# A change to a kernel

A Trainium2 kernel in raw Bass. Each change is traced through the code before it is run; then its result is given, and at the end why.

## The inputs

From the reference program:

~~~python
kernel_name = 'mk_adaln_ffn_d1_seqx_r4_ede8f9'
_drawn_inputs = setup_inputs
def setup_inputs(seed: int=0):
    np.random.seed(seed)
    _w = jnp.asarray
    def _rec_inputs():
        import jax
        import jax.numpy as jnp
        _rk = jax.random.key(seed)
        x = -0.000125 + 0.9999 * jax.random.normal(jax.random.fold_in(_rk, 1), (32, 256, 256), jnp.float32)
        _lenS = 256 - jax.random.randint(jax.random.fold_in(_rk, 7), (32,), 0, max(1, 256 // 4) + 1, jnp.int32)
        _lenS2 = 256 - jax.random.randint(jax.random.fold_in(_rk, 8), (32,), 0, max(1, 256 // 4) + 1, jnp.int32)
        cond_1024 = 0.00513981 + 1.0024 * jax.random.normal(jax.random.fold_in(_rk, 11), (32, 256), jnp.float32)
        return (x, cond_1024)
    x, cond_1024 = _rec_inputs()
    def _L0_cond_setup():
        import jax, jax.numpy as jnp
        import numpy as np
        IN_FEATURES = 256
        OUT_FEATURES = 256
        BATCH = 32
        SEQ = 256
        EPS = 1e-08
        key = jax.random.key(seed)
        k1, k2, k3 = jax.random.split(key, 3)
        Efou = jax.random.normal(k1, (BATCH, SEQ, IN_FEATURES), dtype=jnp.float32)
        y = jax.random.normal(k2, (BATCH, IN_FEATURES), dtype=jnp.float32)
        weight = jax.random.normal(k3, (IN_FEATURES, OUT_FEATURES), dtype=jnp.float32)
        return {'Efou': Efou, 'y': y, 'weight': weight}
    _L0_cond_all = _L0_cond_setup()
    _L0_cond_in = {k: v for k, v in _L0_cond_all.items() if k in ('weight',)}
    del _L0_cond_all
    def _L0_ffn_setup():
        import jax, jax.numpy as jnp
        import numpy as np
        B, S, D = (4, 512, 256)
        EXP = 4
        H = EXP * D
        E = 8
        TOP_K = 2
        key = jax.random.key(seed)
        ks = jax.random.split(key, 8)
        scale1 = 1.0 / np.sqrt(D)
        scale2 = 1.0 / np.sqrt(H)
        x = jax.random.normal(ks[0], (B, S, D), dtype=jnp.float32)
        W1 = jax.random.uniform(ks[1], (E, D, H), jnp.float32, -scale1, scale1)
        b1 = jax.random.uniform(ks[2], (E, H), jnp.float32, -scale1, scale1)
        W2 = jax.random.uniform(ks[3], (E, H, D), jnp.float32, -scale2, scale2)
        b2 = jax.random.uniform(ks[4], (E, D), jnp.float32, -scale2, scale2)
        Wr = jax.random.uniform(ks[5], (D, E), jnp.float32, -scale1, scale1)
        br = jax.random.uniform(ks[6], (E,), jnp.float32, -scale1, scale1)
        return {'input_emb': x, 'W1': W1, 'b1': b1, 'W2': W2, 'b2': b2, 'Wr': Wr, 'br': br}
    _L0_ffn_all = _L0_ffn_setup()
    _L0_ffn_in = {k: v for k, v in _L0_ffn_all.items() if k in ('W1', 'b1', 'W2', 'b2', 'Wr', 'br')}
    del _L0_ffn_all
    return {'x': x, 'cond_1024': cond_1024, 'L0_cond_weight': _L0_cond_in['weight'], 'L0_ffn_W1': _L0_ffn_in['W1'], 'L0_ffn_b1': _L0_ffn_in['b1'], 'L0_ffn_W2': _L0_ffn_in['W2'], 'L0_ffn_b2': _L0_ffn_in['b2'], 'L0_ffn_Wr': _L0_ffn_in['Wr'], 'L0_ffn_br': _L0_ffn_in['br']}
def setup_inputs(seed=0):
    import zlib
    import numpy as np
    out = dict(_drawn_inputs(seed))
    spreads = {}
    factors = {'L0_ffn_b1': 5.447, 'L0_ffn_b2': 4.419}
    for name, (base, spread) in spreads.items():
        noise = np.random.default_rng([zlib.crc32(name.encode()), seed]).standard_normal(out[name].shape)
        drawn = base * np.exp(spread * noise) if base else spread * noise
        out[name] = jnp.asarray(drawn.astype(out[name].dtype))
    for name, factor in factors.items():
        out[name] = (out[name] * factor).astype(out[name].dtype)
    return out
~~~

## The kernel

This version passes the check below. Parts that the changes do not touch are left out, as marked.

~~~python
import concourse.bass as bass
from concourse import mybir
from contextlib import ExitStack
def bass_adaln_moe_ffn(
    nc: bass.Bass,
    x: bass.AP,
    xT: bass.AP,
    condT: bass.AP,
    w: bass.AP,
    wT: bass.AP,
    wr: bass.AP,
    br: bass.AP,
    experts: bass.AP,
    b1: bass.AP,
    b2: bass.AP,
    slot_weight: bass.AP,
    out: bass.AP,
):
    f32 = mybir.dt.float32
    f32r = mybir.dt.float32r
    bf16 = mybir.dt.bfloat16
    i32 = mybir.dt.int32
    ALU = mybir.AluOpType
    ACT = mybir.ActivationFunctionType
    AX = mybir.AxisListType
    ds = bass.ds
    P = 128
    T, D = x.shape
    DC = D // P
    B = condT.shape[2]
    S = T // B
    ST = S // P
    NT = T // P
    E = br.shape[0]
    HC = b1.shape[2]
    NQ = experts.shape[1]
    CQ = HC // NQ
    QW = experts.shape[3]
    W1Q = DC * CQ * P
    TOPK = 2
    Q = (out.shape[0] - T) // P
    TB = Q * P
    MAXB = (TOPK * T + E * (TB - 1)) // TB
    NSC = MAXB * Q
    NJ = -(-T // TB)
    ZW = D + E
    EPS = 1e-8
    LAG = 2
    NHP = 3
    NHX = 4
    HP = 2
    U = 8
    XG = 2
    NS = 4
    NX = 4
    NZ = 3
    GT = U * ST
    NG = NT // GT
    HT = NT // 2
    N_PICK = 17
    FAR = -3.0e38
    NOWHERE = 1024.0
    JW = 2 * E * 2
    TG = P // JW
    NTG = NT // TG
    HG = NTG // 2
    BG = 512 // P
    NSEG = 2 * E
    NJ1 = T // 2 // TB
    N1 = -(-(TOPK * T // 2 - E * (TB - 1)) // TB)
    NSC1 = N1 * Q
    NB_MIN = -(-TOPK * T // TB)
    HOT = 4
    AHOT = 3
    EARLY_ACT = (4,)
    EARLY_POOL = (1, 3, 5)
    LATE_ACT = (8, 9, 12)
    EARLY_DVE = tuple(g for g in range(HG) if g not in EARLY_ACT + EARLY_POOL)
    LATE_DVE = tuple(g for g in range(HG, NTG) if g not in LATE_ACT)
    INIT = 8
    EARLY_COPIES = 3
    z_rows = nc.dram_tensor("z_rows", (T + TB, ZW), f32, kind="Internal").ap()
    d_rows = nc.dram_tensor("d_rows", (B, ZW), f32, kind="Internal").ap()
    ctx = ExitStack()
    with ctx:
        def sb(name, shape, dt, stack=ctx):
            return stack.enter_context(nc.sbuf_tensor(name, shape, dt))
        def sem(name):
            return ctx.enter_context(nc.semaphore(name))
        idx_all = sb("idx_all", [P, NSC + Q], i32)
        idx_early = sb("idx_early", [P, NSC1], i32)
# ... lines 92 to 98 left out
        b1_all = sb("b1_all", [P, E, HC], f32)
        b2_all = sb("b2_all", [P, E, D], f32)
        ident = sb("ident", [P, P], f32)
        ident_r = sb("ident_r", [P, P], f32r)
# ... lines 103 to 109 left out
        raw = [sb(f"raw{k}", [P, QW], f32) for k in range(NQ)]
        w_hi = [sb(f"w_hi{k}", [P, QW], f32r) for k in range(NQ // 2)]
        w_lo = [sb(f"w_lo{k}", [P, QW], f32r) for k in range(NQ // 2)]
        z_row = sb("z_row", [P, Q, ZW], f32)
        r_next = sb("r_next", [P, Q], f32)
        r_cur = sb("r_cur", [P, Q], f32)
        cond_sb = sb("cond_sb", [P, DC, B], f32)
# ... lines 117 to 137 left out
        before = sb("before", [P, P], bf16)
# ... lines 139 to 163 left out
        steps = sb("steps", [P, NJ], f32)
        blocks = sb("blocks", [P, MAXB + 1], f32)
        ended = sb("ended", [P, MAXB + 1], f32)
        row_no = sb("row_no", [P, 1], f32)
        iota_row = sb("iota_row", [P, P], bf16)
        iota_col = sb("iota_col", [P, NSC], f32)
        weight_j = sb("weight_j", [P, NTG], f32)
# ... lines 171 to 175 left out
        work = ExitStack()
        tie_late = sb("tie_late", [P, HT, E], f32, work)
        rest_late = sb("rest_late", [P, HT, E], f32, work)
        rank_late = sb("rank_late", [P, HT, E], f32, work)
        over_late = sb("over_late", [P, 2, TOPK, HT], f32, work)
        col_hot = sb("col_hot", [P, NTG, NSC], bf16, work)
        past_late = sb("past_late", [P, MAXB + 1, NSEG], f32, work)
        work.close()
        z_once = sb("z_once", [P, GT, ZW], f32)
        z_of_group = (z_all[:, GT:2 * GT, :], z_once[:], z_all[:, 0:GT, :], z_all[:, GT:2 * GT, :])
# ... lines 186 to 195 left out
        stage_b = ExitStack()
# ... lines 197 to 199 left out
        h_hi = [sb(f"h_hi{i}", [P, TB], f32r, stage_b) for i in range(NHX)]
        h_lo = [sb(f"h_lo{i}", [P, TB], f32r, stage_b) for i in range(NHX)]
        z_hi = sb("z_hi", [P, DC, TB], f32r, stage_b)
        z_lo = sb("z_lo", [P, DC, TB], f32r, stage_b)
        y = sb("y", [P, Q, D], f32, stage_b)
        b2_r = sb("b2_r", [P, Q, D], f32, stage_b)
        hot = sb("hot", [P, TOPK, HT, 2, E, 2], bf16, stage_b)
        column = [sb(f"column{o}", [P, E, NT], f32, stage_b) for o in range(2)]
        at_first = sb("at_first", [P, E, NT], f32, stage_b)
        col_of = sb("col_of", [P, NT, 2, E, 2], bf16, stage_b)
        row_hot = [sb(f"row_hot{g}", [P, TG, TOPK, P], bf16, stage_b) for g in range(HOT)]
# ... lines 211 to 216 left out
        psum = ctx.enter_context(nc.psum_tensor("psum", [P, 8, 512], f32))
# ... lines 218 to 231 left out
        h_ps = [bank[i] for i in range(HP)]
        y_ps = [bank[NHP + q] for q in range(Q)]
# ... lines 234 to 262 left out
        s_init = sem("s_init")
# ... lines 264 to 281 left out
        s_part = sem("s_part")
# ... lines 283 to 292 left out
        s_idxg = sem("s_idxg")
        s_idxp = sem("s_idxp")
        s_get = sem("s_get")
        s_put = sem("s_put")
        s_zt = sem("s_zt")
        s_zhi = sem("s_zhi")
        s_zlo = sem("s_zlo")
        s_rnext = sem("s_rnext")
# ... lines 301 to 304 left out
        s_hhi = sem("s_hhi")
        s_hlo = sem("s_hlo")
        s_h2 = sem("s_h2")
        s_y = sem("s_y")
        N_CONST = 20
        N_INPUTS = 4
        N_BIAS = 2
        N_EARLY = 2
        N_BLOCKS = 5
        def back(c):
            return NHP if c >= NHP else c + 1 + (HC - 1 - c) % NHP
        def by_tile(a):
            return a.rearrange("p e n -> p n e")
        def blocks_of(eng):
            eng.wait_ge(s_blocks, N_BLOCKS)
            return eng.value_load(n_blocks[0:1, 0:1], min_val=NB_MIN, max_val=MAXB)
        def last_of(eng):
            return eng.value_load(n_blocks[0:1, 1:2], min_val=NB_MIN - 1, max_val=MAXB - 1)
        def row_hot_at(g):
            if g in LATE_DVE:
                n = LATE_DVE.index(g)
                return row_hot[n][:] if n < HOT else row_hot3[n - HOT][:]
            if g in EARLY_DVE:
                return row_hot[EARLY_DVE.index(g)][:]
            if g in EARLY_POOL:
                return row_hot3[EARLY_POOL.index(g)][:]
            return row_hot2[(EARLY_ACT + LATE_ACT).index(g) % AHOT][:]
        def is_early(b):
            return isinstance(b, int) and b < N1
        def expert_of(eng, b):
            if is_early(b):
                eng.wait_ge(s_early, N_EARLY)
                return eng.value_load(early_expert[0:1, b:b + 1], min_val=0, max_val=E - 1)
            if isinstance(b, int):
                eng.wait_ge(s_blocks, N_BLOCKS)
            return eng.value_load(block_expert[0:1, ds(b, 1)], min_val=0, max_val=E - 1)
        def segment_of(eng, b):
            if is_early(b):
                return eng.value_load(early_expert[0:1, b:b + 1], min_val=0, max_val=E - 1)
            return eng.value_load(block_segment[0:1, ds(b, 1)], min_val=0, max_val=NSEG - 1)
        block = ctx.enter_context(nc.Block())
        @block.sync
        def _(sp):
            sp.dma_start(cond_sb[:], condT).then_inc(s_in, 16)
            sp.dma_start(w_sb[:], w.rearrange("(c p) o -> p c o", p=P)).then_inc(s_in, 16)
            sp.dma_start(wT_sb[:], wT.rearrange("(c p) i -> p c i", p=P)).then_inc(s_in, 16)
            sp.dma_start(wr_sb[:], wr.rearrange("(c p) e -> p c e", p=P)).then_inc(s_in, 16)
            for g in range(U // XG):
                sp.dma_start(x_buf[:, g], xT[:, :, g * XG * S:(g + 1) * XG * S]).then_inc(s_x[g], 16)
            def copy_x(i):
                rows = T // INIT
                sp.dma_start(out[ds(i * rows, rows), :], x[ds(i * rows, rows), :]).then_inc(s_init, 16)
            def store_z(g):
                sp.wait_ge(s_pick, (g + 1) * N_PICK)
                sp.dma_start(z_rows[ds(g * GT * P, GT * P), :].rearrange("(n p) z -> p n z", p=P),
                             z_of_group[g]).then_inc(s_zst[g], 16)
            def load_weights(e, k):
                sp.dma_start(raw[k][:], experts[e, k]).then_inc(s_raw[k], 16)
            def load_x(i, g):
                sp.wait_ge(s_xs, ((i - 1) * U + (g + 1) * XG) * DC)
                sp.dma_start(x_buf[:, g], xT[:, :, ds((i * U + g * XG) * S, XG * S)]).then_inc(s_x[g], 16)
# ... lines 366 to 371 left out
            def load_d(i):
                if i >= 2:
                    sp.wait_ge(s_z, (i - 1) * U)
                sp.dma_start(d_rep[:, i % 2].rearrange("p b z -> p (b z)"),
                             d_rows[i * U:(i + 1) * U, :].rearrange("(a b) z -> a (b z)", a=1)
                             .to_broadcast([P, U * ZW])).then_inc(s_drep[i], 16)
# ... lines 378 to 393 left out
            for k in range(NQ):
                load_weights(0, k)
            sp.dma_start(b1_all[:], b1).then_inc(s_expert_bias, 16)
            sp.dma_start(b2_all[:].rearrange("p e d -> p (e d)"),
                         b2.rearrange("(a e) d -> a (e d)", a=1).to_broadcast([P, E * D])).then_inc(s_expert_bias, 16)
            for q in range(Q):
                sp.dma_start(z_rows[T + q * P:T + (q + 1) * P, :], zero[:]).then_inc(s_spare, 16)
            for i in range(1, EARLY_COPIES):
                copy_x(i)
            sp.wait_ge(s_get, 16 * Q)
            for i in range(EARLY_COPIES, INIT):
                copy_x(i)
            sp.wait_ge(s_early, N_EARLY)
            for g in range(1, NSEG):
                if g == E + 1:
                    sp.wait_ge(s_blocks, N_BLOCKS)
                b = sp.value_load(blocks_to[0:1, g - 1:g], min_val=0, max_val=MAXB)
                for k in range(NQ):
                    sp.wait_ge(s_raw[k], g * 16)
                    sp.wait_ge(s_wlo, b * NQ + k + 1)
                    load_weights(g % E, k)
            sp.wait_ge(s_init, INIT * 16)
        @block.gpsimd
        def _(pool):
# ... lines 418 to 447 left out
            def x_lo_of(b):
                pool.wait_ge(s_xhi, b + 1)
                pool.tensor_tensor(out=x_lo[b % NX][:], in0=x_s[b % NS][:], in1=x_hi[b % NX][:].bitcast(f32),
                                   op=ALU.subtract).then_inc(s_xlo, 1)
            def router_columns(b):
                if b >= 2:
                    pool.wait_ge(s_zps, b - 1)
                pool.tensor_copy(w_m[b % 2][:, :, :, D:ZW], m_all[:, :, :, b * E:(b + 1) * E]).then_inc(s_wm, 1)
            for b in range(B):
                x_lo_of(b)
# ... lines 458 to 468 left out
            def fetch(b, index, rows):
                for q in range(Q):
                    pool.indirect_dma_start(
                        out=z_row[:, q, :], out_offset=None, in_=rows,
                        in_offset=bass.IndirectOffsetOnAxis(ap=index[:, b * Q + q:b * Q + q + 1], axis=0)
                    ).then_inc(s_get, 16)
            def rows_written():
                for g in range(2, NG):
                    pool.wait_ge(s_zst[g], 16)
            def gather(b):
                pool.tensor_copy(idx_get[:], idx_all[:, ds(b * Q, Q)]).then_inc(s_idxg, 1)
                pool.wait_ge(s_spare, Q * 16)
                pool.wait_ge(s_idxg, b - 1)
                for q in range(Q):
                    pool.indirect_dma_start(
                        out=z_row[:, q, :], out_offset=None, in_=z_rows,
                        in_offset=bass.IndirectOffsetOnAxis(ap=idx_get[:, q:q + 1], axis=0)).then_inc(s_get, 16)
            def row_free(b):
                pool.wait_ge(s_zt, b + 1)
                pool.wait_ge(s_rnext, b + 1)
            def y_ready(b):
                pool.wait_ge(s_y, (b + 1) * Q)
                pool.wait_ge(s_put, (b + 1) * (16 * Q))
            def put_early(b):
                for q in range(Q):
                    pool.indirect_dma_start(
                        out=out, out_offset=bass.IndirectOffsetOnAxis(ap=idx_early[:, b * Q + q:b * Q + q + 1], axis=0),
                        in_=y[:, q, :], in_offset=None, compute_op=ALU.add).then_inc(s_put, 16)
            def scatter_add(b):
                pool.tensor_copy(idx_put[:], idx_all[:, ds(b * Q, Q)]).then_inc(s_idxp, 1)
                pool.wait_ge(s_init, INIT * 16)
                pool.wait_ge(s_idxp, b + 1)
                for q in range(Q):
                    pool.indirect_dma_start(
                        out=out, out_offset=bass.IndirectOffsetOnAxis(ap=idx_put[:, q:q + 1], axis=0),
                        in_=y[:, q, :], in_offset=None, compute_op=ALU.add).then_inc(s_put, 16)
            pool.memset(idx_get[:], 0).then_inc(s_idxg, N1 - 1)
            pool.memset(idx_put[:], 0).then_inc(s_idxp, N1 - 1)
            pool.wait_ge(s_idxg, N1 - 1)
            pool.wait_ge(s_idxp, N1 - 1)
            pool.wait_ge(s_zst[0], 16)
            pool.wait_ge(s_zst[1], 16)
            pool.wait_ge(s_idx_early, 1)
            fetch(0, idx_early, z_rows[0:T // 2, :])
            for b in range(N1):
                row_free(b)
                if b + 1 < N1:
                    fetch(b + 1, idx_early, z_rows[0:T // 2, :])
                else:
                    pool.wait_ge(s_idx, 2)
                    rows_written()
                    pool.wait_ge(s_spare, Q * 16)
                    fetch(b + 1, idx_all, z_rows)
                if b == 1:
                    pool.wait_ge(s_init, INIT * 16)
                if b >= 1:
                    y_ready(b - 1)
# ... lines 526 to 539 left out
        def _(act):
# ... lines 541 to 543 left out
            def x_s_of(b):
                if b % XG == 0:
                    act.wait_ge(s_x[b % U // XG], (b // U + 1) * 16)
                for c in range(DC):
                    act.activation(x_s[b % NS][:, c, :],
                                   x_buf[:, b % U // XG, c, (b % XG) * S:(b % XG + 1) * S],
                                   ACT.Copy, scale=ys[:, c, b:b + 1]).then_inc(s_xs, 1)
            def x_hi_of(b):
                act.wait_ge(s_xs, (b + 1) * DC)
                act.activation(x_hi[b % NX][:], x_s[b % NS][:], ACT.Copy).then_inc(s_xhi, 1)
# ... lines 554 to 568 left out
            def aways(n, r, g, half):
                if half == 0 and n >= 1:
                    act.wait_ge(s_rowhot2, n)
                for t in range(half * TG // 2, (half + 1) * TG // 2):
                    for k in range(TOPK):
                        act.activation(away[:, t, k, :], iota_row[:], ACT.Abs,
                                       bias=neg_row[:, k, (g - r * HG) * TG + t:(g - r * HG) * TG + t + 1]
                                       ).then_inc(s_away, 1)
            def row_hot_of(n):
                if n >= AHOT:
                    act.wait_ge(s_part, (EARLY_ACT + LATE_ACT)[n - AHOT] + 1)
                act.wait_ge(s_away, (n + 1) * TG * TOPK)
                act.activation(row_hot2[n % AHOT][:], away[:], ACT.Relu, bias=ones[:, 0:1],
                               scale=-1.0).then_inc(s_rowhot2, 1)
            def hot_scaled(r, k):
                act.wait_ge(s_hot, 2 * (r + 1))
                act.activation(hot[:, k, :, 1], hot[:, k, :, 0], ACT.Copy, scale=row_no[:, 0:1]).then_inc(s_hot2, 1)
            def partial_of(g):
                act.wait_ge(s_part, (g // BG + 1) * BG)
                act.activation(partial[:, g * P:(g + 1) * P], part_ps[g // BG][:, (g % BG) * P:(g % BG + 1) * P],
                               ACT.Copy, scale=weight_j[:, g:g + 1]).then_inc(s_psb, 1)
            def col_of_of(r, o, a):
                act.wait_ge(s_column, 2 * r + o + 1)
                tiles = slice(0, NT if r else HT)
                act.activation(col_of[:, tiles, a, :, o], by_tile(column[o][:, :, tiles]), ACT.Copy,
                               bias=float(o)).then_inc(s_colof, 1)
            act.wait_ge(s_bias, N_BIAS * 16)
            act.wait_ge(s_negrow, 1)
# ... lines 597 to 599 left out
                hot_scaled(0, k)
            aways(0, 0, EARLY_ACT[0], 1)
            row_hot_of(0)
            for g in range(BG):
                partial_of(g)
            for o in range(2):
                for a in range(2):
                    col_of_of(0, o, a)
            for g in range(BG, HG):
                partial_of(g)
            def weights_hi(b, k, seg, fresh):
                act.wait_ge(s_raw[k], seg * 16 + 16)
                if not fresh:
                    act.wait_ge(s_h2, (b - 1) * HC + (k + 1) * CQ)
                act.activation(w_hi[k][:], raw[k][:], ACT.Copy).then_inc(s_whi, 1)
            def z_hi_of(b, fresh):
                act.wait_ge(s_zt, b + 1)
                if not fresh:
                    act.wait_ge(s_h1, b * HC)
                for c in range(DC):
                    act.activation(z_hi[:, c, :], zt_ps[c][:, 0:TB], ACT.Copy).then_inc(s_zhi, 1)
            def second_half(b, c):
                if (b, c) == (0, 7):
# ... lines 623 to 628 left out
                                      z_of_group[g]).then_inc(s_zst[g], 16)
                if (b, c) == (5, 6):
                    act.wait_ge(s_negrow, 2)
                    aways(1, 1, LATE_ACT[0], 0)
                if (b, c) == (5, 7):
                    aways(1, 1, LATE_ACT[0], 1)
                if b == 6 and c in (0, 2):
                    hot_scaled(1, c // 2)
                if (b, c) == (6, 3):
                    row_hot_of(1)
                if (b, c) == (6, 6):
                    aways(2, 1, LATE_ACT[1], 0)
                if (b, c) == (6, 7):
                    aways(2, 1, LATE_ACT[1], 1)
                if (b, c) == (7, 3):
                    row_hot_of(2)
                if (b, c) == (7, 6):
                    aways(3, 1, LATE_ACT[2], 0)
                if (b, c) == (7, 7):
                    aways(3, 1, LATE_ACT[2], 1)
                if (b, c) == (8, 3):
                    row_hot_of(3)
                if b in (8, 9) and c in (0, 2):
                    g = HG + (b - 8) * BG + c
                    partial_of(g)
# ... lines 654 to 659 left out
            def block_of_act(b, fresh):
# ... lines 661 to 664 left out
                for c in range(HC):
                    act.wait_ge(s_h1, b * HC + c + 1)
                    if not (fresh and c < NHP):
                        act.wait_ge(s_hlo, b * HC + c + 1 - back(c))
                    act.activation(h[c % NHP][:], h_ps[c % HP][:, 0:TB], ACT.Relu,
                                   bias=b1_all[:, ds(e, 1), c]).then_inc(s_relu, 1)
                    if c == 0:
                        weights_hi(b, 2, seg, fresh)
                    if c == 1:
                        act.wait_ge(s_rcur, b + 1)
                        for q in range(Q):
                            act.activation(b2_r[:, q, :], b2_all[:, ds(e, 1), :].rearrange("p a d -> p (a d)"),
                                           ACT.Copy, scale=r_cur[:, q:q + 1]).then_inc(s_b2r, 1)
                    if c == 2:
                        weights_hi(b, 3, seg, fresh)
# ... lines 680 to 698 left out
        def _(dve):
            done = {}
            def step(ins, s):
                done[s.name] = done.get(s.name, 0) + 1
                ins.then_inc(s, 1)
                dve.wait_ge(s, done[s.name])
# ... lines 705 to 739 left out
            def z_of(b):
                dve.wait_ge(s_zps, b + 1)
                g, u = b // U, b % U
                if u == 0:
                    dve.wait_ge(s_drep[g], 16)
                if b == (NG - 1) * U:
                    dve.wait_ge(s_zst[0], 16)
                dve.tensor_tensor(out=z_of_group[g][:, u * ST:(u + 1) * ST, :], in0=z_ps[b % NZ],
                                  in1=d_rep[:, g % 2, u:u + 1, :].to_broadcast([P, ST, ZW]), op=ALU.mult).then_inc(s_z, 1)
# ... lines 749 to 762 left out
                def over_e(a):
                    return a[:, 0:width].unsqueeze(2).to_broadcast([P, width, E])
# ... lines 765 to 812 left out
            PICK = ((1, 2), (3, 4), (5, 6), (7, 8), (9, 10), (11, 12), (13, 14), (15, 16, 17))
            def last(s):
                dve.wait_ge(s, done[s.name])
            def signal(ins, s):
                done[s.name] = done.get(s.name, 0) + 1
                ins.then_inc(s, 1)
            def by_expert(a, n):
                return a.unsqueeze(2).to_broadcast([P, E, n])
            def position(n, r):
# ... lines 822 to 861 left out
                if n in (10, 11):
                    if r:
                        dve.wait_ge(s_part, HG)
                    o = 11 - n
                    dve.tensor_tensor(out=hot[:, :, :, 0, :, o], in0=picks[:, :, half, :],
# ... lines 867 to 871 left out
            def row_hot_of(r, g):
                if r:
                    dve.wait_ge(s_part, HG)
                t = (g - r * HG) * TG
                dve.tensor_tensor(out=row_hot_at(g).rearrange("p t k r -> p k t r"),
                                  in0=iota_row[:].unsqueeze(1).unsqueeze(1).to_broadcast([P, TOPK, TG, P]),
                                  in1=(row[:] if r else row_ps)[:, :, t:t + TG].unsqueeze(3).to_broadcast([P, TOPK, TG, P]),
                                  op=ALU.is_equal).then_inc(s_rowhot, 1)
            def full_blocks():
                c1 = incl[0][:, :, HT - 1]
                signal(dve.tensor_tensor(out=more[:, :, 0:NJ1], in0=by_expert(c1, NJ1),
                                         in1=steps[:, 1:NJ1 + 1].unsqueeze(1).to_broadcast([P, E, NJ1]), op=ALU.is_ge), s_block)
                last(s_block)
                signal(dve.tensor_reduce(full_e[:], more[:, :, 0:NJ1], AX.X, ALU.add), s_block)
                last(s_block)
                signal(dve.tensor_tensor_scan(ends[:, 0:E], ones[:, 0:E], full_e[:], 0.0, ALU.mult, ALU.add), s_block)
                dve.tensor_scalar(full_q[:], full_e[:], float(Q), None, ALU.mult).then_inc(s_dec, 1)
                last(s_block)
                signal(dve.tensor_tensor(out=full_from[:], in0=ends[:, 0:E], in1=full_e[:], op=ALU.subtract), s_block)
            def early_tables():
                last(s_block)
                signal(dve.tensor_tensor(out=past[:], in0=blocks[:, 0:N1].unsqueeze(2).to_broadcast([P, N1, E]),
                                         in1=ends[:, 0:E].unsqueeze(1).to_broadcast([P, N1, E]), op=ALU.is_ge), s_block)
                dve.tensor_copy(blocks_to[:, 0:E], ends[:, 0:E]).then_inc(s_early, 1)
                last(s_block)
                signal(dve.tensor_reduce(ended[:, 0:N1], past[:], AX.X, ALU.add), s_block)
                for k in range(NQ):
                    dve.memset(began[:, k:k + 1], 0.0).then_inc(s_wlo, 1)
                last(s_block)
                dve.tensor_copy(early_expert[:], ended[:, 0:N1]).then_inc(s_early, 1)
            def first_column(r):
                tiles = slice(0, NT if r else HT)
                n = NT if r else HT
                last(s_block)
                last(s_place)
                signal(dve.scalar_tensor_tensor(out=at_first[:, :, tiles], in0=by_expert(full_from[:], n), scalar=float(Q),
                                                in1=col_i[:, :, tiles], op0=ALU.mult, op1=ALU.add), s_block)
            def beyond(r, o):
                tiles = slice(0, NT if r else HT)
                n = NT if r else HT
                if r:
                    dve.wait_ge(s_colof, 4)
                dve.wait_ge(s_dec, 1)
                signal(dve.scalar_tensor_tensor(out=column[o][:, :, tiles], in0=col_i[:, :, tiles], scalar=float(o),
                                                in1=by_expert(full_q[:], n), op0=ALU.add, op1=ALU.is_ge), s_block)
            def early_column(o):
                last(s_block)
                dve.scalar_tensor_tensor(out=column[o][:, :, 0:HT], in0=column[o][:, :, 0:HT], scalar=NOWHERE,
                                         in1=at_first[:, :, 0:HT], op0=ALU.mult, op1=ALU.add).then_inc(s_column, 1)
            def late_jump(o):
                last(s_block)
                signal(dve.tensor_tensor(out=column[o][:], in0=column[o][:], in1=by_expert(jump[:], NT), op=ALU.mult), s_block)
            def late_column(o):
                last(s_block)
                dve.tensor_tensor(out=column[o][:], in0=column[o][:], in1=at_first[:], op=ALU.add).then_inc(s_column, 1)
# ... lines 927 to 961 left out
                early_column(o)
            row_hot_of(0, EARLY_DVE[2])
            row_hot_of(0, EARLY_DVE[3])
            early_tables()
            dve.wait_ge(s_colps, 1)
            step(dve.tensor_copy(col_j[:, 0:HG], col_ps[:, 0:HG]), s_colj)
            dve.tensor_tensor(out=col_hot_early[:], in0=iota_col[:, 0:NSC1].unsqueeze(1).to_broadcast([P, HG, NSC1]),
                              in1=col_j[:, 0:HG].unsqueeze(2).to_broadcast([P, HG, NSC1]),
                              op=ALU.is_equal).then_inc(s_colhot, 1)
            dve.wait_ge(s_tab, 1)
            dve.tensor_scalar(idx_early[:], table_ps[:, 0:NSC1], -1.0, None, ALU.add).then_inc(s_idx_early, 1)
            def second_half(n):
                if n <= N_PICK:
# ... lines 975 to 1059 left out
                if n == 59:
                    last(s_block)
                    dve.scalar_tensor_tensor(out=idx_all[:, 0:NSC], in0=free_id[:], scalar=-1.0, in1=table_ps,
                                             op0=ALU.add, op1=ALU.add).then_inc(s_idx, 1)
                    dve.tensor_scalar(idx_all[:, NSC:NSC + Q], spare[:, NSC:NSC + Q], -1.0, None, ALU.add).then_inc(s_idx, 1)
            TURN = {2: (1, 2), 6: (3, 4), 7: (5,)}
            def weights_lo(b, k):
                dve.wait_ge(s_whi, b * NQ + k + 1)
                dve.tensor_tensor(out=w_lo[k][:], in0=raw[k][:], in1=w_hi[k][:].bitcast(f32),
                                  op=ALU.subtract).then_inc(s_wlo, 1)
            def z_lo_of(b):
                for c in range(DC):
                    dve.wait_ge(s_zhi, b * DC + c + 1)
                    dve.tensor_tensor(out=z_lo[:, c, :], in0=zt_ps[c][:, 0:TB], in1=z_hi[:, c, :].bitcast(f32),
                                      op=ALU.subtract).then_inc(s_zlo, 1)
            def take_weights(b, fresh):
                e = expert_of(dve, b)
                dve.wait_ge(s_get, (b + 1) * (16 * Q))
                if not fresh:
                    dve.wait_ge(s_rcur, b)
                dve.tensor_copy(r_next[:], z_row[:, :, ds(e + D, 1)].rearrange("p q a -> p (q a)")).then_inc(s_rnext, 1)
            def y_of(b):
                dve.wait_ge(s_h2, (b + 1) * HC)
                dve.wait_ge(s_b2r, (b + 1) * Q)
                dve.wait_ge(s_put, (b + 1) * (16 * Q))
                for q in range(Q):
                    dve.scalar_tensor_tensor(out=y[:, q, :], in0=y_ps[q][:, 0:D], scalar=r_cur[:, q:q + 1],
                                             in1=b2_r[:, q, :], op0=ALU.mult, op1=ALU.add).then_inc(s_y, 1)
            def weights_of_block(b, fresh):
                dve.wait_ge(s_rnext, b + 1)
                if not fresh:
                    dve.wait_ge(s_y, b * Q)
                dve.tensor_copy(r_cur[:], r_next[:]).then_inc(s_rcur, 1)
            def block_of_dve(b, fresh):
                if not fresh:
                    y_of(b - 1)
                weights_of_block(b, fresh)
                for c in range(HC):
                    i = c % NHX
                    dve.wait_ge(s_relu, b * HC + c + 1)
                    if not (fresh and c < NHX):
                        dve.wait_ge(s_h2, b * HC + c + 1 - NHX)
                    dve.tensor_copy(h_hi[i][:], h[c % NHP][:]).then_inc(s_hhi, 1)
                    dve.wait_ge(s_hhi, b * HC + c + 1)
                    dve.tensor_tensor(out=h_lo[i][:], in0=h[c % NHP][:], in1=h_hi[i][:].bitcast(f32),
                                      op=ALU.subtract).then_inc(s_hlo, 1)
                    if c == 1:
                        weights_lo(b, 2)
                    if c == 3:
                        weights_lo(b, 3)
                    if c == (HC - 2 if fresh else 3):
                        take_weights(b + 1, False)
                    if c == 4:
                        weights_lo(b + 1, 0)
                    if c == 5:
                        weights_lo(b + 1, 1)
                    if is_early(b):
                        for t in TURN.get(c, ()):
                            second_half(b * 5 + t)
                z_lo_of(b + 1)
# ... lines 1120 to 1130 left out
        def _(pe):
# ... lines 1132 to 1164 left out
            def ranks(r):
                half = chosen[:, :, r * HT:(r + 1) * HT]
                pe.wait_ge(s_chosen, r + 2)
                pe.matmul(rank_ps, before[:], half, start=True, stop=True).then_inc(s_rank, 1)
                pe.matmul(total_ps, ones_bf[:], half, start=True, stop=True).then_inc(s_rank, 1)
# ... lines 1170 to 1191 left out
            def columns(r):
                pe.wait_ge(s_colof, 4 * (r + 1))
                for g in range(NTG if r else HG):
                    ins = pe.matmul(col_ps[:, g:g + 1],
                                    col_of[:, g * TG:(g + 1) * TG].rearrange("p t s e o -> p (t s e o)"),
                                    ident_bf[:, 0:1], start=True, stop=True)
                ins.then_inc(s_colps, 1)
            def table(r):
                groups, width = (NTG, NSC) if r else (HG, NSC1)
                pe.wait_ge(s_colhot, 1 + 4 * r)
                for g in range(groups):
                    pe.wait_ge(s_psb, g + 1)
                    ins = pe.matmul(table_ps[:, 0:width], partial[:, g * P:(g + 1) * P], (col_hot if r else col_hot_early)[:, g, :],
                                    start=(g == 0), stop=(g == groups - 1))
                ins.then_inc(s_tab, 1)
# ... lines 1207 to 1225 left out
                if (b, c) == (11, 2):
                    table(1)
            def transpose_z(b):
                pe.wait_ge(s_get, (b + 1) * (16 * Q))
                for c in range(DC):
                    for q in range(Q):
                        ins = pe.transpose(zt_ps[c][:, q * P:(q + 1) * P].bitcast(f32r),
                                           z_row[:, q, c * P:(c + 1) * P].bitcast(f32r), ident_r[:])
                ins.then_inc(s_zt, 1)
            def w1(part, c, dc):
                o = dc * CQ * P + (c % CQ) * P
                return part[c // CQ][:, o:o + P]
            def w2(part, c):
                o = W1Q + (c % CQ) * D
                return part[c // CQ][:, o:o + D]
            def first_product(b, c, fresh):
                if c % CQ == 0:
                    pe.wait_ge(s_wlo, (b + 1) * NQ + c // CQ + 1)
                if not (fresh and c < HP):
                    pe.wait_ge(s_relu, b * HC + c + 1 - HP)
                hp = h_ps[c % HP][:, 0:TB]
                for dc in range(DC):
# ... lines 1248 to 1253 left out
            def second_product(b, c, fresh):
                pe.wait_ge(s_hlo, b * HC + c + 1)
                if c == 0 and not fresh:
                    pe.wait_ge(s_y, b * Q)
                for q in range(Q):
                    hi = h_hi[c % NHX][:, q * P:(q + 1) * P]
                    lo = h_lo[c % NHX][:, q * P:(q + 1) * P]
                    yp = y_ps[q][:, 0:D]
                    pe.matmul(yp, hi, w2(w_hi, c), start=(c == 0), stop=False)
                    pe.matmul(yp, hi, w2(w_lo, c), start=False, stop=False)
                    ins = pe.matmul(yp, lo, w2(w_hi, c), start=False, stop=(c == HC - 1))
                ins.then_inc(s_h2, 1)
            def block_of_pe(b, fresh):
                for c in range(HC):
                    if c == (HC - 1 if fresh else 2):
                        transpose_z(b + 1)
                    first_product(b, c, fresh)
                    if c >= LAG:
                        second_product(b, c - LAG, fresh)
                    if is_early(b):
                        second_half(b, c)
                for c in range(HC - LAG, HC):
                    second_product(b, c, fresh)
# ... lines 1277 to 1282 left out
def kernel(**inputs):
# ... lines 1284 to 1287 left out
    P = 128
    Q = 3
    a = {k: _np.asarray(v) for k, v in inputs.items()}
    x = a["x"]
    B, S, D = x.shape
    w = a["L0_cond_weight"]
    W1, W2 = a["L0_ffn_W1"], a["L0_ffn_W2"]
    E, _, H = W1.shape
    HC, DC, NQ = H // P, D // P, 4
# ... lines 1297 to 1310 left out
    NT = B * S // P
    JW = 4 * E
# ... lines 1313 to 1317 left out
    args = [nc.dram_tensor(k, v.shape, _mybir.dt.from_np(v.dtype), kind="ExternalInput").ap()
            for k, v in arrays.items()]
    out = nc.dram_tensor("out", (B * S + Q * P, D), _mybir.dt.from_np(x.dtype), kind="ExternalOutput").ap()
# ... lines 1321 to 1324 left out
~~~

## The check

Each version is built for the chip and then run in the instruction-level simulator with its race detector on. The run must end, and the outputs must be finite and agree with the reference within bounds. A version can fail by a data race, a semaphore race, a deadlock, NaN or inf, wrong values, a read of memory that it has not written, or a refusal by the build. The simulator fills memory that was never written with NaN and refuses most reads of bytes that still belong to an earlier tile.

## Change 1, to the kernel above

~~~diff
--- before.py
+++ after.py
@@ -72,8 +72,9 @@
     NB_MIN = -(-TOPK * T // TB)
     HOT = 4
     AHOT = 3
-    EARLY_ACT = (4,)
-    EARLY_POOL = (1, 3, 5)
+    EARLY_ACT = (2, 5)
+    EARLY_POOL = (3,)
+    ACT_HI = (3, 6, 7)
     LATE_ACT = (8, 9, 12)
     EARLY_DVE = tuple(g for g in range(HG) if g not in EARLY_ACT + EARLY_POOL)
     LATE_DVE = tuple(g for g in range(HG, NTG) if g not in LATE_ACT)
@@ -110,7 +111,7 @@
         raw = [sb(f"raw{k}", [P, QW], f32) for k in range(NQ)]
         w_hi = [sb(f"w_hi{k}", [P, QW], f32r) for k in range(NQ // 2)]
         w_lo = [sb(f"w_lo{k}", [P, QW], f32r) for k in range(NQ // 2)]
-        z_row = sb("z_row", [P, Q, ZW], f32)
+        z_row = [sb(f"z_row{i}", [P, Q, ZW], f32) for i in range(2)]
         r_next = sb("r_next", [P, Q], f32)
         r_cur = sb("r_cur", [P, Q], f32)
         cond_sb = sb("cond_sb", [P, DC, B], f32)
@@ -179,6 +180,7 @@
         rank_late = sb("rank_late", [P, HT, E], f32, work)
         over_late = sb("over_late", [P, 2, TOPK, HT], f32, work)
         col_hot = sb("col_hot", [P, NTG, NSC], bf16, work)
+        y_other = sb("y_other", [P, Q, D], f32, work)
         past_late = sb("past_late", [P, MAXB + 1, NSEG], f32, work)
         work.close()
         z_once = sb("z_once", [P, GT, ZW], f32)
@@ -201,7 +203,7 @@
         h_lo = [sb(f"h_lo{i}", [P, TB], f32r, stage_b) for i in range(NHX)]
         z_hi = sb("z_hi", [P, DC, TB], f32r, stage_b)
         z_lo = sb("z_lo", [P, DC, TB], f32r, stage_b)
-        y = sb("y", [P, Q, D], f32, stage_b)
+        y = [sb("y0", [P, Q, D], f32, stage_b), y_other]
         b2_r = sb("b2_r", [P, Q, D], f32, stage_b)
         hot = sb("hot", [P, TOPK, HT, 2, E, 2], bf16, stage_b)
         column = [sb(f"column{o}", [P, E, NT], f32, stage_b) for o in range(2)]
@@ -293,6 +295,7 @@
         s_idxg = sem("s_idxg")
         s_idxp = sem("s_idxp")
         s_get = sem("s_get")
+        s_hhi_act = sem("s_hhi_act")
         s_put = sem("s_put")
         s_zt = sem("s_zt")
         s_zhi = sem("s_zhi")
@@ -325,12 +328,20 @@
                 n = LATE_DVE.index(g)
                 return row_hot[n][:] if n < HOT else row_hot3[n - HOT][:]
             if g in EARLY_DVE:
-                return row_hot[EARLY_DVE.index(g)][:]
+                return row_hot[EARLY_DVE.index(g) % HOT][:]
             if g in EARLY_POOL:
                 return row_hot3[EARLY_POOL.index(g)][:]
             return row_hot2[(EARLY_ACT + LATE_ACT).index(g) % AHOT][:]
         def is_early(b):
             return isinstance(b, int) and b < N1
+        def row_of(b):
+            return z_row[b % 2] if is_early(b) else z_row[0]
+        def y_at(b):
+            return y[b % 2] if isinstance(b, int) and b < N1 - 1 else y[0]
+        def rows_here(eng, b):
+            eng.wait_ge(s_get, (b + 1) * (16 * Q))
+        def act_hi(b, c):
+            return isinstance(b, int) and b < N1 - 1 and c in ACT_HI
         def expert_of(eng, b):
             if is_early(b):
                 eng.wait_ge(s_early, N_EARLY)
@@ -400,8 +411,9 @@
                 sp.dma_start(z_rows[T + q * P:T + (q + 1) * P, :], zero[:]).then_inc(s_spare, 16)
             for i in range(1, EARLY_COPIES):
                 copy_x(i)
-            sp.wait_ge(s_get, 16 * Q)
+            sp.wait_ge(s_get, 2 * 16 * Q)
             for i in range(EARLY_COPIES, INIT):
+                sp.wait_ge(s_init, i * 16)
                 copy_x(i)
             sp.wait_ge(s_early, N_EARLY)
             for g in range(1, NSEG):
@@ -469,7 +481,7 @@
             def fetch(b, index, rows):
                 for q in range(Q):
                     pool.indirect_dma_start(
-                        out=z_row[:, q, :], out_offset=None, in_=rows,
+                        out=row_of(b)[:, q, :], out_offset=None, in_=rows,
                         in_offset=bass.IndirectOffsetOnAxis(ap=index[:, b * Q + q:b * Q + q + 1], axis=0)
                     ).then_inc(s_get, 16)
             def rows_written():
@@ -481,7 +493,7 @@
                 pool.wait_ge(s_idxg, b - 1)
                 for q in range(Q):
                     pool.indirect_dma_start(
-                        out=z_row[:, q, :], out_offset=None, in_=z_rows,
+                        out=z_row[0][:, q, :], out_offset=None, in_=z_rows,
                         in_offset=bass.IndirectOffsetOnAxis(ap=idx_get[:, q:q + 1], axis=0)).then_inc(s_get, 16)
             def row_free(b):
                 pool.wait_ge(s_zt, b + 1)
@@ -493,7 +505,7 @@
                 for q in range(Q):
                     pool.indirect_dma_start(
                         out=out, out_offset=bass.IndirectOffsetOnAxis(ap=idx_early[:, b * Q + q:b * Q + q + 1], axis=0),
-                        in_=y[:, q, :], in_offset=None, compute_op=ALU.add).then_inc(s_put, 16)
+                        in_=y_at(b)[:, q, :], in_offset=None, compute_op=ALU.add).then_inc(s_put, 16)
             def scatter_add(b):
                 pool.tensor_copy(idx_put[:], idx_all[:, ds(b * Q, Q)]).then_inc(s_idxp, 1)
                 pool.wait_ge(s_init, INIT * 16)
@@ -501,7 +513,7 @@
                 for q in range(Q):
                     pool.indirect_dma_start(
                         out=out, out_offset=bass.IndirectOffsetOnAxis(ap=idx_put[:, q:q + 1], axis=0),
-                        in_=y[:, q, :], in_offset=None, compute_op=ALU.add).then_inc(s_put, 16)
+                        in_=y[0][:, q, :], in_offset=None, compute_op=ALU.add).then_inc(s_put, 16)
             pool.memset(idx_get[:], 0).then_inc(s_idxg, N1 - 1)
             pool.memset(idx_put[:], 0).then_inc(s_idxp, N1 - 1)
             pool.wait_ge(s_idxg, N1 - 1)
@@ -510,11 +522,14 @@
             pool.wait_ge(s_zst[1], 16)
             pool.wait_ge(s_idx_early, 1)
             fetch(0, idx_early, z_rows[0:T // 2, :])
+            pool.wait_ge(s_get, 16 * Q)
+            fetch(1, idx_early, z_rows[0:T // 2, :])
             for b in range(N1):
                 row_free(b)
-                if b + 1 < N1:
-                    fetch(b + 1, idx_early, z_rows[0:T // 2, :])
-                else:
+                if b + 2 < N1:
+                    pool.wait_ge(s_get, (b + 2) * 16 * Q)
+                    fetch(b + 2, idx_early, z_rows[0:T // 2, :])
+                if b + 1 == N1:
                     pool.wait_ge(s_idx, 2)
                     rows_written()
                     pool.wait_ge(s_spare, Q * 16)
@@ -600,11 +615,14 @@
                 hot_scaled(0, k)
             aways(0, 0, EARLY_ACT[0], 1)
             row_hot_of(0)
-            for g in range(BG):
-                partial_of(g)
+            aways(1, 0, EARLY_ACT[1], 0)
+            aways(1, 0, EARLY_ACT[1], 1)
+            row_hot_of(1)
             for o in range(2):
                 for a in range(2):
                     col_of_of(0, o, a)
+            for g in range(BG):
+                partial_of(g)
             for g in range(BG, HG):
                 partial_of(g)
             def weights_hi(b, k, seg, fresh):
@@ -629,25 +647,25 @@
                                       z_of_group[g]).then_inc(s_zst[g], 16)
                 if (b, c) == (5, 6):
                     act.wait_ge(s_negrow, 2)
-                    aways(1, 1, LATE_ACT[0], 0)
+                    aways(2, 1, LATE_ACT[0], 0)
                 if (b, c) == (5, 7):
-                    aways(1, 1, LATE_ACT[0], 1)
+                    aways(2, 1, LATE_ACT[0], 1)
                 if b == 6 and c in (0, 2):
                     hot_scaled(1, c // 2)
                 if (b, c) == (6, 3):
-                    row_hot_of(1)
+                    row_hot_of(2)
                 if (b, c) == (6, 6):
-                    aways(2, 1, LATE_ACT[1], 0)
+                    aways(3, 1, LATE_ACT[1], 0)
                 if (b, c) == (6, 7):
-                    aways(2, 1, LATE_ACT[1], 1)
+                    aways(3, 1, LATE_ACT[1], 1)
                 if (b, c) == (7, 3):
-                    row_hot_of(2)
+                    row_hot_of(3)
                 if (b, c) == (7, 6):
-                    aways(3, 1, LATE_ACT[2], 0)
+                    aways(4, 1, LATE_ACT[2], 0)
                 if (b, c) == (7, 7):
-                    aways(3, 1, LATE_ACT[2], 1)
+                    aways(4, 1, LATE_ACT[2], 1)
                 if (b, c) == (8, 3):
-                    row_hot_of(3)
+                    row_hot_of(4)
                 if b in (8, 9) and c in (0, 2):
                     g = HG + (b - 8) * BG + c
                     partial_of(g)
@@ -666,6 +684,10 @@
                     act.wait_ge(s_h1, b * HC + c + 1)
                     if not (fresh and c < NHP):
                         act.wait_ge(s_hlo, b * HC + c + 1 - back(c))
+                    if act_hi(b, c):
+                        act.wait_ge(s_h2, b * HC + c + 1 - NHX)
+                        act.activation(h_hi[c % NHX][:], h_ps[c % HP][:, 0:TB], ACT.Relu,
+                                       bias=b1_all[:, ds(e, 1), c]).then_inc(s_hhi_act, 1)
                     act.activation(h[c % NHP][:], h_ps[c % HP][:, 0:TB], ACT.Relu,
                                    bias=b1_all[:, ds(e, 1), c]).then_inc(s_relu, 1)
                     if c == 0:
@@ -872,6 +894,8 @@
             def row_hot_of(r, g):
                 if r:
                     dve.wait_ge(s_part, HG)
+                elif EARLY_DVE.index(g) >= HOT:
+                    dve.wait_ge(s_part, EARLY_DVE[EARLY_DVE.index(g) - HOT] + 1)
                 t = (g - r * HG) * TG
                 dve.tensor_tensor(out=row_hot_at(g).rearrange("p t k r -> p k t r"),
                                   in0=iota_row[:].unsqueeze(1).unsqueeze(1).to_broadcast([P, TOPK, TG, P]),
@@ -962,6 +986,7 @@
                 early_column(o)
             row_hot_of(0, EARLY_DVE[2])
             row_hot_of(0, EARLY_DVE[3])
+            row_hot_of(0, EARLY_DVE[4])
             early_tables()
             dve.wait_ge(s_colps, 1)
             step(dve.tensor_copy(col_j[:, 0:HG], col_ps[:, 0:HG]), s_colj)
@@ -1074,16 +1099,16 @@
                                       op=ALU.subtract).then_inc(s_zlo, 1)
             def take_weights(b, fresh):
                 e = expert_of(dve, b)
-                dve.wait_ge(s_get, (b + 1) * (16 * Q))
+                rows_here(dve, b)
                 if not fresh:
                     dve.wait_ge(s_rcur, b)
-                dve.tensor_copy(r_next[:], z_row[:, :, ds(e + D, 1)].rearrange("p q a -> p (q a)")).then_inc(s_rnext, 1)
+                dve.tensor_copy(r_next[:], row_of(b)[:, :, ds(e + D, 1)].rearrange("p q a -> p (q a)")).then_inc(s_rnext, 1)
             def y_of(b):
                 dve.wait_ge(s_h2, (b + 1) * HC)
                 dve.wait_ge(s_b2r, (b + 1) * Q)
-                dve.wait_ge(s_put, (b + 1) * (16 * Q))
+                dve.wait_ge(s_put, (b if isinstance(b, int) and b < N1 - 1 else b + 1) * (16 * Q))
                 for q in range(Q):
-                    dve.scalar_tensor_tensor(out=y[:, q, :], in0=y_ps[q][:, 0:D], scalar=r_cur[:, q:q + 1],
+                    dve.scalar_tensor_tensor(out=y_at(b)[:, q, :], in0=y_ps[q][:, 0:D], scalar=r_cur[:, q:q + 1],
                                              in1=b2_r[:, q, :], op0=ALU.mult, op1=ALU.add).then_inc(s_y, 1)
             def weights_of_block(b, fresh):
                 dve.wait_ge(s_rnext, b + 1)
@@ -1091,6 +1116,7 @@
                     dve.wait_ge(s_y, b * Q)
                 dve.tensor_copy(r_cur[:], r_next[:]).then_inc(s_rcur, 1)
             def block_of_dve(b, fresh):
+                given = sum(act_hi(b - 1, c) for c in (HC - 2, HC - 1)) if isinstance(b, int) and b >= 1 else 0
                 if not fresh:
                     y_of(b - 1)
                 weights_of_block(b, fresh)
@@ -1099,8 +1125,13 @@
                     dve.wait_ge(s_relu, b * HC + c + 1)
                     if not (fresh and c < NHX):
                         dve.wait_ge(s_h2, b * HC + c + 1 - NHX)
-                    dve.tensor_copy(h_hi[i][:], h[c % NHP][:]).then_inc(s_hhi, 1)
-                    dve.wait_ge(s_hhi, b * HC + c + 1)
+                    if act_hi(b, c):
+                        dve.wait_ge(s_hhi_act, b * len(ACT_HI) + ACT_HI.index(c) + 1)
+                        given += 1
+                    else:
+                        dve.tensor_copy(h_hi[i][:], h[c % NHP][:]).then_inc(s_hhi, 1 + given)
+                        given = 0
+                        dve.wait_ge(s_hhi, b * HC + c + 1)
                     dve.tensor_tensor(out=h_lo[i][:], in0=h[c % NHP][:], in1=h_hi[i][:].bitcast(f32),
                                       op=ALU.subtract).then_inc(s_hlo, 1)
                     if c == 1:
@@ -1226,11 +1257,11 @@
                 if (b, c) == (11, 2):
                     table(1)
             def transpose_z(b):
-                pe.wait_ge(s_get, (b + 1) * (16 * Q))
+                rows_here(pe, b)
                 for c in range(DC):
                     for q in range(Q):
                         ins = pe.transpose(zt_ps[c][:, q * P:(q + 1) * P].bitcast(f32r),
-                                           z_row[:, q, c * P:(c + 1) * P].bitcast(f32r), ident_r[:])
+                                           row_of(b)[:, q, c * P:(c + 1) * P].bitcast(f32r), ident_r[:])
                 ins.then_inc(s_zt, 1)
             def w1(part, c, dc):
                 o = dc * CQ * P + (c % CQ) * P
~~~

### Trace

1. Hunks in order.
 - Group lists: EARLY_ACT=(2,5), EARLY_POOL=(3,), new ACT_HI=(3,6,7). EARLY_DVE becomes (0,1,4,6,7).
 - `z_row` becomes two buffers.
 - `y_other` is placed in `work`; `y` becomes [y0, y_other].
 - New semaphore `s_hhi_act`.
 - `row_hot_at` takes index % HOT; helpers `row_of`, `y_at`, `rows_here`, `act_hi`.
 - SP waits `s_get` at 96 and chains the copies on `s_init`.
 - fetch, gather, put_early and scatter_add use the new buffers; Pool fetches two blocks ahead.
 - ACT makes a second early row_hot, and `col_of_of` moves before `partial_of`; late `aways`/`row_hot_of` numbers rise by one.
 - `block_of_act` writes `h_hi` directly for some c.
 - DVE: `row_hot_of` waits `s_part`, EARLY_DVE[4] is added, `y_of` waits a lower `s_put`, and `s_hhi` is incremented by 1+given.
 - PE transposes from `row_of(b)`.

2. Constants: T=8192, Q=3, TB=384, HC=8, E=8, NT=64, HT=32, TG=4, NTG=16, HG=8, MAXB=50, NSC=150. N1=ceil((8192-3064)/384)=14.

3. Row fetches. Does one `s_get` count mix two fetches? fetch(0), then `pool.wait_ge(s_get, 16 * Q)` (48), then fetch(1). At b=0, `row_free(0)` and `(b + 2) * 16 * Q`=96 precede fetch(2). At b=11, 13*48 precedes fetch(13). At b=12 neither branch fires, and b=13 fetches 14. At most one fetch is in flight, so every `rows_here` threshold means its own fetch landed.

4. Is a row buffer overwritten early? fetch(b+2) writes z_row[b%2], last used by block b. `row_free(b)` waits for `s_zt` and `s_rnext` at b+1, the transpose and the weight read. Block 13 uses z_row[1] and block 14 z_row[0], whose last user, 12, was freed at b=12. Symbolic b gives z_row[0] in `row_of`, matching gather's `z_row[0][:, q, :]`. The buffers agree.

5. SP's `s_get` wait of 96: fetch(1) needs only fetch(0), nothing later from SP, so no cycle. The first chained wait is `s_init` 48 at i=3, with copies 1 and 2 printed just before. Copy 0 is in a left-out line, but the final total INIT*16 needs it. Pool still waits for all 128 at b=1 before put 0. Copies and accumulates stay apart.

6. y buffers. The old y_of(0) waited for 48 before any put, so 48 arrives in advance, from a left-out line. For b<13 the wait is b*48, which means puts through b-2. y_of(2) writes y[0] after put 0 (96). y_of(12) writes y[0] after put 10. y_of(13) uses y[0] and waits 14*48, covering put 12. `y_ready` keeps one put in flight. put_early uses `y_at(b)`; scatter_add's initial `s_idxp` of 13 and wait of b+1 show it begins at 13, where y_at(13)=y[0]. Accumulates still do not overlap.

7. Where does `y_other` live? Bytes in `work`: 1024+1024+1024+512+4800=8384, then y_other to 11456, past_late 51*16*4=3264 to 14720. z_once, placed over the same start, is 16*264*4=16896, so it covers all of them. y_other therefore aliases z_once, group 1's rows. Their last reader is the store giving `s_zst[1]`, itself issued after `s_pick`. Pool waits `s_zst[1]` before fetch(0); DVE sees `s_get` before any y. past_late and the other late tables keep distinct bytes. That closes the overlap. z_row's growth is 3168 bytes per partition; the total cannot be formed.

8. ACT's `h_hi`. For c=3, 6, 7 slots are 3, 2, 3. The wait is `s_h2` at b*8+c-3, so the second product of the slot's previous user is finished; that product had waited `s_hlo`, covering DVE's read. Can ACT hang? ACT holds `s_h1` for c, issued by PE after second product c-3, or after the previous block. No cycle. DVE's h_lo waits `s_relu` and `s_hhi_act` at b*3+index+1. PE's second product waits `s_hlo`, which covers the ACT write through DVE.

9. h_ps is now read twice by ACT, while PE's reuse waits only `s_relu` on the second read. The Trainium skill describes ScalarE's queue as strict FIFO; the h_hi read is the earlier instruction, with the same source and size. An ACT write of f32r in SBUF already occurs in `w_hi`, and a PSUM source with the same bias is what the neighbouring Relu uses. The Relu values agree, so h-h_hi is still the remainder.

10. `s_hhi` by hand. Block 0: 1,2,3; c=3 skipped; c=4 adds 2 to reach 5; c=5 reaches 6; 6 and 7 skipped. Block 1: given=2, c=0 adds 3 to reach 9, the waited value b*8+1. Block 13 starts with 2 and skips nothing; block 14 starts with 0. The counts match.

11. Early row_hot on DVE. EARLY_DVE[4]=7 reuses row_hot[0]; the wait is `s_part` at 1, i.e. group 0 consumed. Groups 0 and 1 need DVE's first two, issued earlier, so PE can reach 1 provided `parts`, partly left out, takes them in group order. The late users wait `s_part` at HG.

12. Early row_hot on ACT. `aways(1, 0, 5, 0)` waits `s_rowhot2` at 1 before reusing `away`; row_hot_of(1) waits `s_away` 16. Late n=2 uses slot 2, unused before. n=3 waits `s_part` 3 for slot 0 and n=4 waits 6 for slot 1. `row_hot_at` gives groups 8, 9, 12 the slots 2, 0, 1. The numbering fits. Late neg_row rewrites follow the early table, whose partials already depended on these groups.

13. `partial_of` after `col_of_of`: could this cycle? `s_column` comes from DVE's early_column, before the wait for `s_colps`. PE's columns need only `s_colof`; the table needs `s_psb`. No cycle. However, the old order had partials 0 to 3 finished before PE's `columns(0)`; now ACT may read part_ps[0] while PE writes `col_ps`. The bank map of part_ps and col_ps is left out. The Trainium skill warns that two engines on one bank and quadrant collide. Nothing printed places them together, so this remains an open risk rather than a finding.

14. Weighing: the printed counts, slots and aliases all hold. The riskiest new access is DVE's y_other write over z_once, closed by `pool.wait_ge(s_zst[1], 16)` before the first fetch. The unseen bank map and the unseen thresholds in `parts` limit confidence; a data race would be the likeliest failure. The forecast is that the version passes.

Verdict before the run: it passes the check (chance of passing: 67 in 100).

### Result

The version passed the check. It also gave the right result on a Trainium2 chip.

## Why change 1 passed

A near version failed with a semaphore race:

~~~text
SemaphoreRace: SP (I-114) waits for semaphore $137 s_init >= 32, which can be met by SP (I-109) (incremented it to 32) and also by SP (I-110) (incremented it to 48): on hardware the wait may pass after either.
~~~

From that version to this one (the hunks that bear on the fault; 7 others are left out):

~~~diff
--- before.py
+++ after.py
@@ -417,8 +412,7 @@
             for i in range(1, EARLY_COPIES):
                 copy_x(i)
-            for i in range(2):
-                sp.wait_ge(s_get_early[i], 16 * Q)
+            sp.wait_ge(s_get, 2 * 16 * Q)
             for i in range(EARLY_COPIES, INIT):
-                sp.wait_ge(s_init, (i - 1) * 16)
+                sp.wait_ge(s_init, i * 16)
                 copy_x(i)
             sp.wait_ge(s_early, N_EARLY)
~~~

The easiest place to break was SP's new wait inside the copy loop. Copies 0, 1 and 2 each add 16 to `s_init`, and nothing printed orders their completion, so only 48 says that all three have landed. `sp.wait_ge(s_init, i * 16)` asks for 48 at i=3. It then asks for 64 after copy 3, and so on up to 112 at i=7. Each threshold is the sum of every increment issued so far, so one state alone meets it.

The near version had `(i - 1) * 16`, which is 32 at i=3 with 48 already issued. Its message names that wait, "s_init >= 32", and two increments that can meet it: I-109, taking it to 32, and I-110, taking it to 48.

The rule comes from the message. The DMA page agrees for transfers that share a semaphore: they finish independently, and a partial count does not tell which one landed.

The printed hunk also replaces SP's waits on two `s_get_early` semaphores with one wait on `s_get`. The near run's message says nothing of it, so what that difference alone would have done is not run. In the passing version the `s_get` count closes, since one fetch is in flight at a time, and so does `s_hhi`, which reaches 9 at block 1, c=0.

The trace in hindsight. The forecast was right. Step 5 decided it: it put the first chained wait at 48, with copies 0, 1 and 2 behind it, which is the full sum. It did not go on to the later thresholds, 64 to 112, which hold in the same way. Step 3 closed the `s_get` count, whose wait the printed hunk also alters, and step 10 closed the `s_hhi` count.



Step 5 rested on a left-out line for copy 0; the message, with increments to 32 and then 48, fits it. Step 6 took the initial 48 on `s_put` from a left-out line, step 11 assumed the group order in `parts`, and step 13 left the bank map open. The pass shows only that the check reported no fault there, and the chip's right result is separate evidence for the chip.

To carry over. When a change adds a wait between DMAs that share one semaphore, check that the threshold equals the sum of all increments issued before it, or that each increment it leaves out is ordered after the ones it counts; otherwise a lower one can be met by more than one of the transfers still in flight.
